# A change to a kernel

A Trainium2 kernel in raw Bass. Each change is traced through the code before it is run; then its result is given, and at the end why.

## The inputs

From the reference program:

~~~python
kernel_name = 'mk_xattn_seq_d2_seqx_r2_52de28'
~~~

The reference program's inputs, by name, type and shape:

~~~text
x: float32 [8, 512, 512]
ctx_1024: float32 [8, 512, 512]
fside_Bx1xSxS2_0: float32 [8, 1, 512, 512]
mask_Bx1x1xS2_ik0: int32 [8, 1, 1, 512]
mask_1x1xSxS_ik0: int32 [1, 1, 512, 512]
L0_xattn_w_q: float32 [512, 1024]
L0_xattn_w_k: float32 [512, 1024]
L0_xattn_w_v: float32 [512, 1024]
L0_xattn_w_o: float32 [1024, 512]
L0_xattn_ln_g: float32 [512]
L0_xattn_ln_b: float32 [512]
L1_xattn_sa_wq: float32 [512, 512]
L1_xattn_sa_bq: float32 [512]
L1_xattn_sa_wk: float32 [512, 512]
L1_xattn_sa_bk: float32 [512]
L1_xattn_sa_wv: float32 [512, 512]
L1_xattn_sa_bv: float32 [512]
L1_xattn_sa_wo: float32 [512, 512]
L1_xattn_sa_bo: float32 [512]
L1_xattn_ca_wq: float32 [512, 512]
L1_xattn_ca_bq: float32 [512]
L1_xattn_ca_wk: float32 [512, 512]
L1_xattn_ca_bk: float32 [512]
L1_xattn_ca_wv: float32 [512, 512]
L1_xattn_ca_bv: float32 [512]
L1_xattn_ca_wo: float32 [512, 512]
L1_xattn_ca_bo: float32 [512]
L1_xattn_ff_w1: float32 [2048, 512]
L1_xattn_ff_b1: float32 [2048]
L1_xattn_ff_w2: float32 [512, 2048]
L1_xattn_ff_b2: float32 [512]
L1_xattn_ln1_g: float32 [512]
L1_xattn_ln1_b: float32 [512]
L1_xattn_ln2_g: float32 [512]
L1_xattn_ln2_b: float32 [512]
L1_xattn_ln3_g: float32 [512]
L1_xattn_ln3_b: float32 [512]
~~~

## The kernel

This version passes the check below. Parts that the changes do not touch are left out, as marked.

~~~python
from contextlib import ExitStack
B, S, D, FF = 8, 512, 512, 2048
P = 128
NT = S // P
KT = D // P
NF = FF // P
AD = 512
NG = AD // P
COL = {"SA": 0, "CA": 12, "FF": 24, "ZERO": 40}
NCOL = 40
CONSTS = 4
WARM = 20
ROW = {"L0": 0, "SA": 1, "CA": 2, "FF": 3}
# ... lines 14 to 23 left out
STAGES = [
    Stage("L0a", 64, "x_t", "x", "half", True, "side", False, 0.0, None, "ZERO"),
    Stage("L0b", 64, "x_t", "half", "x1", True, "side", True, 1e-6, "L0", "ZERO"),
    Stage("SA", 32, "x1", "x1", "x2", False, "mask", True, 1e-5, "SA", "SA"),
    Stage("CA", 32, "x2", "x2", "x3", True, None, True, 1e-5, "CA", "CA"),
]
BLOCK = {"L0a": 0, "L0b": 4, "SA": 8, "CA": 12, "FF": 16}
FF_EPS = 1e-5
STEPS = [
# ... lines 33 to 35 left out
    "X_LO",
    "HEAD_SUM",
    "J_LO",
    "OUT_SUM",
# ... lines 40 to 74 left out
    "W_TAKE", "KEEP_LOAD", "KEEP_HI", "KEEP_LO", "KEEP",
]
SAME = {"LOAD_X", "X_TURN", "X_HI", "X_LO", "LOAD_C", "C_HI", "C_LO", "LOAD_MASK", "ROWMASK", "LOAD_SIDE", "SIDE"}
PLACE = {("L0a", "Q"): 0, ("L0a", "K"): 1, ("L0a", "V"): 2, ("L0a", "O"): 3,
         ("L0b", "Q"): 2, ("L0b", "K"): 0, ("L0b", "V"): 1, ("L0b", "O"): 3,
         ("SA", "Q"): 1, ("SA", "K"): 2, ("SA", "V"): 0, ("SA", "O"): 3,
         ("CA", "Q"): 0, ("CA", "K"): 1, ("CA", "V"): 2, ("CA", "O"): 3,
         ("FF", "U0"): 2, ("FF", "U1"): 0, ("FF", "U2"): 1, ("FF", "U3"): 5,
         ("FF", "D0"): 4, ("FF", "D1"): 6, ("FF", "D2"): 7, ("FF", "D3"): 3}
XS, CS, FBS, YS = (0, 1), (2, 3), (4, 5, 6, 7), (8, 9, 10, 11)
WEIGHTS = {
    "open": [("L0a", "Q", (4, 2, 8, 0), (-39.8, -37, -36, -35), (-29.9, -28.6, 3, 9)),
             ("L0a", "K", (5, 3, 9, 1), (-39, -36.8, -35.8, -34.8), (-29.5, -28.5, 6, 13)),
             ("L0a", "V", (6, 7, 10, 11), (-38, -37.8, -35.6, -35.4), (-28.9, -28.8, 0.5, 1)),
             ("L0a", "O", (10, 11, 8, 9), (4, 5, 7, 8), (11, 12, 14, 15))],
    ("last", 0): [("L0b", "Q", XS + CS, (2, 2, 3, 3), (15, 15.5, 16, 16.5)),
                  ("L0b", "K", XS + CS, (16, 16.5, 17, 17.5), (19, 19.5, 20, 20.5)),
                  ("L0b", "V", XS + CS, (20, 20.5, 21, 21.5), (23, 23.5, 24, 24.5))],
    ("first", 1): [("L0b", "O", YS, (24, 24.5, 25.5, 26), (28, 29, 30, 30.5))],
# ... lines 94 to 102 stand in the diff
    T, ev = STAGES[i].steps, []
    tile, start, every, steps = KEEP_AHEAD[i]
    last = min([first for first, *_ in KEEP_AHEAD.values() if first > tile] + [len(KEPT)])
    for n in range(tile, last):
        for step, after in steps:
            at = start + every * (n - tile) + after
            if at // T == batch:
# ... lines 110 to 124 stand in the diff
        for kt in range(KT):
            tile = (stage, kind, kt)
            if kt < len(loads) and loads[kt] is not None:
                ev.append((loads[kt], "W_LOAD", (tile, buffers[kt]), None, 0, None))
            if splits:
                ev.append((splits[kt], "W_HI", tile, None, 0, None))
                ev.append((splits[kt] + 0.5, "W_LO", tile, None, 0, None))
    return ev
WIDE = {
    "PV": (8.5, 8.5, 10, 10), "HEAD_LO": 10.5, "HEAD_SUM": 11,
# ... lines 135 to 137 left out
    "JOB": {
        ("Q", 0): ((-9.5, -9, -9, -8), -5.5, -5),
        ("Q", 1): ((-1, -1, -1, 0), 1.5, 2),
        ("Q", 2): ((8, 8, 8, 8), 8.5, 10),
        ("Q", 3): ((16.5, 18, 18.5, 18.5), 19, 19.5),
        ("K", 0): ((-4, -3, -3, -2.5), -2, -1.5),
        ("K", 1): ((2, 2.5, 2.5, 3), 4, 4.5),
        ("K", 2): ((10, 10, 11, 11), 11.5, 12),
        ("K", 3): ((19.5, 19.5, 19.5, 19.5), 20.5, 21),
        ("V", 0, 0): ((-5, -5, -5, -5), -4, -3.5),
        ("V", 0, 1): ((-2, -2, -2, -2), -0.5, 1),
        ("V", 1, 0): ((4, 4.5, 6, 6), 7, 8),
        ("V", 1, 1): ((13, 14, 14, 14), 14.5, 15.5),
    },
    "OUT": ((41, 41.5, 41.5, 41.5), (42, 42, 42, 42), (44, 44, 44, 44), (47, 47, 48, 48)),
    "X_HI": (-12.5, -12.5, -12, -11.5),
    "X_LO": (-12, -12, -11, -9.5),
# ... lines 155 to 160 left out
    "OUT_SUM": (42, 43.5, 45, 48.5),
# ... lines 162 to 170 left out
NARROW = {
    "PV": (8, 9, 10, 10), "HEAD_LO": 10.5, "HEAD_SUM": 11,
# ... lines 173 to 175 left out
    "JOB": {
        ("Q", 0): ((-10, -10, -9, -8), -6.5, -5.5),
        ("Q", 1): ((5, 5.5, 7, 7), 8.5, 9),
        ("Q", 2): ((23, 24, 24.5, 24.5), 25, 26),
        ("Q", 3): ((35, 39, 40, 40.5), 43, 43.5),
        ("K", 0): ((-6, -6, -5, -5), -4.5, -4),
        ("K", 1): ((10, 10, 11, 11), 13, 13.5),
        ("K", 2): ((25.5, 25.5, 26, 26.5), 27.5, 28.5),
        ("K", 3): ((42, 43, 43, 43.5), 44.5, 45.5),
        ("V", 0, 0): ((-5, -3, -2, -1), 3.5, 4),
        ("V", 0, 1): ((-1, 0.5, 2.5, 3), 7, 8),
        ("V", 1, 0): ((26.5, 28.5, 29.5, 30.5), 32, 32.5),
        ("V", 1, 1): ((31, 32, 33.5, 34), 40.5, 41),
    },
    "OUT": ((75.5, 75.5, 77.5, 77.5), (78.5, 79.5, 79.5, 79.5), (81.5, 82.5, 83.5, 85.5), (85.5, 85.5, 87, 87)),
    "X_TURN": (-19, -17.5, -16, -14),
    "X_HI": (-19, -17.5, -15.5, -12),
    "X_LO": (-18, -16, -12, -11.5),
# ... lines 194 to 199 left out
    "OUT_SUM": (79.5, 84, 86, 88),
# ... lines 201 to 207 left out
LEAD = {
    "STACK": ((-3, -2.5, -2.5), NARROW["STACK"][1]),
    "JOB": {
        ("Q", 0): ((-7.5, -7.5, -7.5, -7.5), -7, -5.5),
        ("K", 0): ((-7, -7, -6.5, -6), -5, -4),
        ("V", 0, 0): ((-4.5, -4.5, -4.5, -4.5), -4, -3),
        ("V", 0, 1): ((-4.5, -3.5, -3.5, -3.5), -2.5, -1),
# ... lines 215 to 217 left out
    "X_LO": (-10, -9.5, -8.5, -8),
    "LOAD_X": (-16.5, -13.5, -11, -10),
}
FORWARD = {
    "OUT": ((12, 12, 13, 13), (15, 15, 16, 16), (18, 18, 19, 19), (21, 21, 22, 22)),
    "OUT_SUM": (14, 17, 20, 23), "SQUARE": (15, 18, 21, 24), "VAR": (16, 19, 22, 25), "CENTRE": (18, 21, 24, 27),
# ... lines 224 to 226 left out
def timetable(st, table):
    T, NH = st.steps, st.heads
    ev = []
    def add(slot, step, what=0):
        ev.append((slot, step, what))
# ... lines 232 to 239 left out
        for kt in range(NT):
            add(NT * h + table["PV"][kt], "PV", (h, kt))
        steps = ["HEAD_LO", "HEAD_SUM"]
        for step in steps:
# ... lines 244 to 250 left out
        for part, slot in enumerate(parts):
# ... lines 252 to 255 left out
        for part, slot in enumerate(table["OUT"][tt]):
# ... lines 257 to 263 left out
        for step in steps:
# ... lines 265 to 269 left out
def laid(st):
    return st is not None and st.dk == 64
# ... lines 272 to 274 left out
    return step in ("J_HI", "J_LO") and what[:2] == ("V", 0) or step == "JOB" and what[0][:2] == ("V", 0)
# ... lines 276 to 284 left out
def last_batch(st):
    own = timetable(st, table_of(st))
    if st.name == "L0b":
        shift, heads = 32, 8
        late = {}
        for slot, step, what in timetable(STAGES[-1], NARROW):
# ... lines 291 to 296 left out
        keep = lambda step, what: step in ("EXP", "TURN", "P_HI", "P_LO") or step in by_group and what < NG - 1
# ... lines 298 to 303 left out
def own_steps(st, batch=timetable, offs=(-1, 0, 1)):
# ... lines 305 to 309 left out
    st, ev = STAGES[i], []
    for slot, step, what in first_batch(st):
# ... lines 312 to 317 left out
def drain_steps(i):
    st = STAGES[i]
    return [(slot - st.steps, step, what, st, -1, B - 1) for slot, step, what in last_batch(st) if slot >= st.steps]
def in_order(ev, seam=None):
    own = SEAM.get(seam, {})
    name = lambda e: (e[1], e[2], e[3].name if e[3] else None, e[4])
    return [e[1:] for e in sorted(ev, key=lambda e: (own.get(name(e), e[0]), STEPS.index(e[1]), e[4]))]
OPENING = {
    "LOAD_X": (-40, -39.6, -39.4, -39.2), "X_HI": (-30, -29.8, -29.7, -29.6), "X_LO": (-30, -29.8, -29.7, -29.6),
    "LOAD_C": (-38.8, -38.6, -38.4, -38.2), "C_HI": (-29.4, -29.3, -29.2, -29.1), "C_LO": (-28.9, -28.8, -28.7, -28.6),
    "JOB": {("Q", 0): (-29, -29, -29, -29), ("K", 0): (-28.5, -28.5, -28.5, -28.5)},
    "J_HI": {("Q", 0): -29, ("K", 0): -28.4}, "J_LO": {("Q", 0): -28.5, ("K", 0): -28.15},
# ... lines 330 to 332 left out
def aside(what, kt, st):
    return ASIDE.get((what, kt)) if laid(st) else None
def by_columns(stage, kind):
    return stage == "L0a" and kind in "QKV"
def opening():
    ev = []
    for slot, step, what, *rest in lead_steps(0) + [e for e in weight_steps("open") if e[0] < 0]:
        row = OPENING.get(step, {})
        if step == "JOB":
            slot = row[what[0]][what[1]] if what[0] in row else slot
        elif isinstance(row, tuple):
            slot = row[what]
        else:
            slot = row.get(what, slot)
        ev.append((slot, step, what, *rest))
    return ev
def first_pass(i):
    st, ev = STAGES[i], []
# ... lines 351 to 353 left out
    if st.name == "SA":
# ... lines 355 to 362 left out
def middle_pass(i, batch=None):
    return in_order(own_steps(STAGES[i]) + keep_steps(i, batch))
def last_pass(i):
    st = STAGES[i]
    ev = own_steps(st, offs=(-1,)) + own_steps(st, last_batch, (0,))
    if i + 1 < len(STAGES):
        ev += [(e[0] + st.steps,) + e[1:] for e in lead_steps(i + 1)]
    else:
        for tt in range(NT):
            ev += [(st.steps + NARROW[step][tt], step, tt, None, 1, 0) for step in ("LOAD_X", "X_TURN", "X_HI", "X_LO")]
    return in_order(ev + weight_steps(("last", i)) + take_steps(("last", i)) + keep_steps(i, B - 1), ("last", i))
def forward_first_pass():
    T = STAGES[-1].steps
    ev = [(e[0] + T,) + e[1:] for e in drain_steps(len(STAGES) - 1)]
    def add(slot, step, what, at=0):
        ev.append((slot, step, what, None, 0, at))
# ... lines 379 to 384 left out
    for tt in range(NT):
# ... lines 386 to 388 left out
        add(98 + 2 * tt, "X_LO", tt, 1)
        add(96 + tt, "LOAD_RES", tt)
        add(100 + tt, "RES", tt)
    add(95, "LOAD_ROWS", "FF")
    add(106, "SUMS", 0)
    return in_order(ev + weight_steps("ff") + take_steps("ff"), "ff")
# ... lines 395 to 399 left out
def weight_order():
    tiles = []
    for i in range(len(STAGES)):
# ... lines 403 to 406 left out
class Tally:
    def __init__(self, sem, unit=1, credit=0):
        self.sem, self.unit, self.credit = sem, unit, credit
        self.n, self.marks = 0, {}
    def next(self):
        self.n += 1
        return self.n - 1
    def mark(self, name):
        self.marks[name] = self.n - 1
    def marked(self, name):
        return self.marks.get(name)
    def done(self, n):
        return self.unit * (n + 1) + self.credit
class RingTally(Tally):
    def __init__(self, sems, unit=16, credit=0):
        Tally.__init__(self, None, unit, credit)
        self.sems = sems
    def slot(self, n):
# ... lines 425 to 427 left out
    def done(self, n):
        return self.unit * (n // len(self.sems) + 1) + self.credit
def build(nc, x, x_t, ctx_t, side, key_mask, pair_mask, w, rows, cols, out):
    import concourse.bass as bass
    from concourse import mybir
    F32, F32R, I32 = mybir.dt.float32, mybir.dt.float32r, mybir.dt.int32
    ALU, ACT = mybir.AluOpType, mybir.ActivationFunctionType
    BIG = 3.0e38
    FILL = 1.0e30
# ... lines 437 to 443 stand in the diff
        def sem(name):
            return stack.enter_context(nc.semaphore(name))
        W = sb("W", [P, 8, KT, D], F32R)
        R = sb("R", [P, 8, KT, D], F32R)
        cT = R[:, 0:2]
        VAL = R[:, 2:4].rearrange("p a k n -> p (a k n)").rearrange("p (k n) -> p k n", k=NT)
        PT = [R[:, 4 + 2 * i:6 + 2 * i] for i in range(2)]
        xT = sb("xT", [P, 2, KT, S], F32R)
        RAW = sb("RAW", [P, 8, D])
# ... lines 453 to 458 left out
        OT = sb("OT", [P, 2, NG, S], F32R)
        OG = sb("OG", [P, S])
        Y = sb("Y", [P, NT, D])
        ROWS = sb("ROWS", [P, 3, D])
        COLS = sb("COLS", [P, NCOL + NG])
# ... lines 464 to 475 left out
        SPARE = sb("SPARE", [P, D], mybir.dt.bfloat16)
# ... lines 477 to 488 left out
        rows_full = sem("rows_full")
        y_full = [sem(f"y_full{i}") for i in range(NT)]
        y_stored = [sem(f"y_stored{i}") for i in range(NT)]
        const_ready = sem("const_ready")
        ident_ready = sem("ident_ready")
        ident_zero = sem("ident_zero")
        x_hi = sem("x_hi")
        laid_hi = sem("laid_hi")
# ... lines 497 to 503 stand in the diff
        tile_kept = sem("tile_kept")
        w_rest = sem("w_rest")
        cs_hi = sem("cs_hi")
        cs_lo = sem("cs_lo")
        s_full = sem("s_full")
        s_evac = sem("s_evac")
        exp_done = sem("exp_done")
# ... lines 511 to 518 left out
        pv_evac = sem("pv_evac")
        o_hi = sem("o_hi")
        o_lo = sem("o_lo")
        j_full = sem("j_full")
        j_hi = sem("j_hi")
        j_evac = sem("j_evac")
# ... lines 525 to 532 left out
        y_done = sem("y_done")
# ... lines 534 to 536 left out
        y_shifted = sem("y_shifted")
# ... lines 538 to 545 left out
        def w_place(place, part):
            return (W if place < 4 else R)[:, 2 * (place % 4) + part]
        def w_part(stage, kind, part):
            return w_place(PLACE[stage, kind], part)
        def w_tile(stage, kind, part, n):
            return w_part(stage, kind, part)[:, :, n * P:(n + 1) * P] if by_columns(stage, kind) else w_part(stage, kind, part)[:, n]
        def w_staged(stage, kind, buffer):
            return staged(buffer).rearrange("p (k c) -> p k c", k=KT) if by_columns(stage, kind) else staged(buffer)
        def staged(buffer):
            return RAW[:, buffer] if buffer < 8 else Y[:, buffer - 8]
        def f32(ap):
            return ap.bitcast(F32)
        def by_parts(st):
            return st is not None and st.norm and st.dk == 32
        def turned(place):
            return psT[:, place]
        def places(st):
            i = STAGES.index(st)
            order = [what if step == "TURN" else ("R", what) for step, what, *_ in middle_pass(i) if step in ("TURN", "R_TURN")]
# ... lines 565 to 567 left out
        def prob(st, k):
            if k in beside(st):
                return PR[:, 3]
            return PR[:, (k - sum(1 for b in beside(st) if b < k)) % 3]
# ... lines 572 to 574 left out
        def bias_col(st, which, g):
            return COL[st.cols] + (0 if st.cols == "ZERO" else "QKV".index(which) * NG) + g
# ... lines 577 to 582 left out
        def passes(run, settled):
            for i, st in enumerate(STAGES):
# ... lines 585 to 588 left out
                run(last_pass(i), B - 1)
            run(forward_first_pass(), 0)
        order = weight_order()
        where = {what[0]: what[1] for key in WEIGHTS for _, step, what, *_ in weight_steps(key) if step == "W_LOAD"}
        def split_count(tile):
            return 1 + sum(1 for other, n in order.items() if n < order[tile] and on_pool(other) == on_pool(tile))
        def raw_tile(tile):
            n = KEPT.index(tile)
# ... lines 597 to 612 stand in the diff
            holds = {}
            def weight_gone(buffer):
                if buffer in holds:
                    tile = holds.pop(buffer)
                    if tile[0] == "X":
                        sp.wait_ge(laid_lo, tal["laid_lo"].done(tile[1]))
                    elif tile[0] == "C":
                        sp.wait_ge(cs_lo, tal["cs_lo"].done(tile[1]))
# ... lines 621 to 630 left out
            def load_x(src, b, tt):
                i = tal["xs"].next()
                weight_gone(XS[tal["xs"].slot(i)])
# ... lines 634 to 640 left out
                sp.dma_start(xs[:, tal["xs"].slot(i)], dram[src][b, tt * P:(tt + 1) * P, :]).then_inc(
                    tal["xs"].sem_of(i), 16)
            def load_w(tile, buffer):
                stage, kind, kt = tile
# ... lines 645 to 650 left out
                elif buffer in FBS:
                    used = tal["s"].marked(("side", buffer - FBS[0]))
# ... lines 653 to 657 left out
                sp.dma_start(staged(buffer), w[weight_block(stage, kind), kt * P:(kt + 1) * P, :]).then_inc(ws_full[buffer], 16)
            def weight_block(stage, kind):
                return BLOCK[stage] + "QKVO".index(kind) if stage != "FF" else BLOCK[stage] + 4 * "UD".index(kind[0]) + int(kind[1])
            def keep_load(stage, kind, kt):
                if tal["keep"].n:
                    sp.wait_ge(tile_kept, tal["keep"].done(tal["keep"].n - 1))
                n = KEPT.index((stage, kind, kt))
                if n >= KEEP_AHEAD[3][0]:
                    sp.wait_ge(s_evac, tal["s"].done(tal["s"].marked(("side", 0))))
                elif n >= KEEP_AHEAD[2][0]:
                    weight_gone(CS[0])
                    sp.wait_ge(cs_lo, tal["cs_lo"].done(tal["cs_lo"].n - 1))
                    sp.wait_ge(s_evac, tal["s"].done(tal["s"].marked("wide")))
                sp.dma_start(raw_tile((stage, kind, kt)), w[weight_block(stage, kind), kt * P:(kt + 1) * P, :]).then_inc(tile_full, 16)
# ... lines 672 to 692 stand in the diff
                weight_gone(CS[tal["cs"].slot(i)])
                if ring_of_two:
                    sp.wait_ge(cs_lo, tal["cs_lo"].done(n - 2))
                elif n >= NT:
                    sp.wait_ge(cs_lo, tal["cs_lo"].done(n - NT))
                sp.dma_start(cs[:, tal["cs"].slot(i)], ctx_t[b, tt * P:(tt + 1) * P, :]).then_inc(
                    tal["cs"].sem_of(i), 16)
            def load_res(res, b, tt):
# ... lines 701 to 708 left out
            def load_rows(name):
                if name == "L0":
                    sp.wait_ge(tile_kept, tal["keep"].done(tal["keep"].n - 1))
                    sp.dma_start(COLS[:, 0:NCOL], cols).then_inc(rows_full, 16)
                for k in range(1 if name == "L0" else 0, 3):
                    sp.dma_start(ROWS[:, k], rows[ROW[name], k:k + 1, :].to_broadcast([P, D])).then_inc(rows_full, 16)
            def run(steps, batch):
                for step, k, st, off, at in steps:
                    b = data(st, batch + off if at is None else at)
                    if step == "MAX":
                        tal["s"].next()
                        if st.bias:
                            tal["s"].mark(("side", k % NT))
                        if st.dk == 64:
                            tal["s"].mark("wide")
# ... lines 724 to 741 stand in the diff
                        load_aside("X", k, aside("X", k, st), b)
                    elif step == "LOAD_X":
                        load_x("x3" if st is None else st.src, b, k)
                    elif step == "LOAD_C" and aside("C", k, st):
                        load_aside("C", k, aside("C", k, st), b)
                    elif step == "LOAD_C":
                        load_c(b, k, not laid(st))
                    elif step == "LOAD_MASK":
                        last = tal["side_ready"].marked(NT - 1)
                        if last is not None:
                            sp.wait_ge(side_ready, tal["side_ready"].done(last))
                        sp.dma_start(ROWS[:, 0].bitcast(I32), key_mask[b, 0, 0:1, :].to_broadcast([P, S])).then_inc(
                            mask_full, 16)
                    elif step in ("LOAD_SIDE", "LOAD_PAIR"):
                        i = tal["side"].next()
                        weight_gone(FBS[k])
                        last = tal["s"].marked(("side", k))
                        if last is not None:
                            sp.wait_ge(s_evac, tal["s"].done(last))
# ... lines 761 to 767 left out
                    elif step == "STORE":
                        which, ready = (("shifted", y_shifted) if by_parts(st) else ("y_done", y_done) if st.norm else
# ... lines 770 to 783 left out
            def ff_stores(b):
                for tt in range(NT):
                    store("out", "y_done", y_done, b, tt)
# ... lines 787 to 797 left out
        def _(pe):
            tal = dict(xs=RingTally(xs_full), laid_lo=Tally(laid_lo, credit=NT), cs_lo=Tally(cs_lo, credit=2), s=Tally(s_evac, credit=2),
                       exp=Tally(exp_done), spread=Tally(r_spread), t=Tally(t_evac, credit=2), pv=Tally(pv_evac, credit=1),
                       o_lo=Tally(o_lo, credit=1), j=Tally(j_evac, credit=2), stack=Tally(stacked, unit=3),
                       u=Tally(h_full, credit=2), h=Tally(h_lo, credit=4), acc=Tally(acc_evac, credit=NT))
            split_seen, taken = [0, 0], set()
            pe.sem_inc(h_used, 4)
            pe.wait_ge(ident_ready, 1)
            for _ in range(WARM):
                nc.tensor.transpose(psV[:, 0:P], ID[:, :], ID[:, :])
            pe.wait_ge(qs_zero, 1)
            def three(dst, a, b, first=True, last=True):
                nc.tensor.matmul(dst, a[0], b[0], start=first, stop=False)
                nc.tensor.matmul(dst, a[0], b[1], start=False, stop=False)
                return nc.tensor.matmul(dst, a[1], b[0], start=False, stop=last)
            def parts(t, kt, cols):
                return [t[:, p, kt, cols] for p in range(2)]
            def w_parts(stage, kind, kt, cols):
                return [w_part(stage, kind, p)[:, kt, cols] for p in range(2)]
# ... lines 817 to 825 stand in the diff
                    split_seen[by] = count
                    pe.wait_ge(w_rest if by else w_lo, count)
            def x_turn(tt):
                i = tal["xs"].next()
                n = tal["j"].next()
                tal["j"].mark(("x", tt))
                pe.wait_ge(tal["xs"].sem_of(i), tal["xs"].done(i))
                pe.wait_ge(j_evac, tal["j"].done(n - 2))
                for kt in range(KT):
                    mm = nc.tensor.transpose(psJ[:, n % 2, kt * P:(kt + 1) * P],
                                             xs[:, tal["xs"].slot(i), kt * P:(kt + 1) * P], ID[:, :])
                mm.then_inc(j_full, 1)
            place = {st.name: places(st) for st in STAGES}
            def score(st, k, first):
                h, qt = divmod(k, NT)
                n = tal["s"].next()
                if qt == 0:
                    if first and st.name == "SA" and h < 2:
# ... lines 844 to 855 left out
            def turn_place(st, what):
                tal["t"].next()
                last = tal["t"].marked(("place", place[st.name][what]))
                if last is not None:
                    pe.wait_ge(t_evac, tal["t"].done(last))
                tal["t"].mark(("place", place[st.name][what]))
                return turned(place[st.name][what])
            def turn(st, k):
# ... lines 864 to 869 left out
                tal["t"].mark(("turned", k))
            def turn_reciprocals(st, g):
                i = tal["spread"].next()
                pe.wait_ge(r_spread, tal["spread"].done(i))
                dst = turn_place(st, ("R", g))
# ... lines 875 to 877 left out
            def values(st, h, kt):
                dk = st.dk
                if kt == 0:
                    n = tal["pv"].next()
                    pe.wait_ge(t_evac, tal["t"].done(tal["t"].marked(("turned", NT * h + NT - 1))))
                    pe.wait_ge(pv_evac, tal["pv"].done(n - 1))
                if h % (st.heads // 2) == 0 and kt % 2 == 0:
                    made = tal["j"].marked(("V", h // (st.heads // 2), kt // 2))
                    pe.wait_ge(j_evac, tal["j"].done(made))
# ... lines 887 to 892 left out
            def job(st, name, part, first):
                src = cT if st.context else xT
                if part == 0:
                    n = tal["j"].next()
                    tal["j"].mark(name)
                    if name == ("Q", 0) and not laid(st) or name in (("K", 0), ("V", 0, 0), ("V", 0, 1)) and not st.context:
                        pe.wait_ge(j_evac, tal["j"].done(tal["j"].marked(("x", NT - 1))))
                    if name == ("OUT", 0):
                        pe.wait_ge(o_lo, tal["o_lo"].done(tal["o_lo"].marked(NG - 1)))
                    pe.wait_ge(j_evac, tal["j"].done(n - 2))
                n = tal["j"].n - 1
                assert tal["j"].marked(name) == n
                kind, last = name[0], part == KT - 1
                if name == ("Q", 0) and laid(st):
                    pe.wait_ge(laid_lo, tal["laid_lo"].done(tal["laid_lo"].marked(part)))
                if name == ("K", 0) and st.context:
                    pe.wait_ge(cs_lo, tal["cs_lo"].done(tal["cs_lo"].marked(part)))
                if name in (("V", 0, 0), ("V", 0, 1)) and st.context and part < 2:
                    pe.wait_ge(cs_lo, tal["cs_lo"].done(tal["cs_lo"].marked(2 * part + 1)))
                if first and by_columns(st.name, kind[0]):
                    if part == 0:
                        for tile in (2 * name[1], 2 * name[1] + 1) if kind == "V" else (name[1],):
                            need_weight(st.name, kind, tile)
                elif first:
                    for kt in (range(2 * (part % 2), 2 * (part % 2) + 2) if kind == "V" else [part]):
                        need_weight(st.name, kind[0], kt)
                if kind in "QK":
                    cols = slice(name[1] * P, (name[1] + 1) * P)
                    data = xT if kind == "Q" else src
                    mm = three(psJ[:, n % 2], w_parts(st.name, kind, part, cols), parts(data, part, slice(0, S)), part == 0, last)
                elif kind == "OUT":
                    tile = slice(name[1] * P, (name[1] + 1) * P)
                    mm = three(psJ[:, n % 2], parts(OT, part, tile), w_parts(st.name, "O", part, slice(0, D)), part == 0, last)
                else:
                    half, which = AD // 2, part // 2
                    tile = slice((2 * name[2] + which) * P, (2 * name[2] + which + 1) * P)
                    for kt in (0, 1) if part % 2 == 0 else (2, 3):
                        mm = three(psJ[:, n % 2, which * half:(which + 1) * half], parts(src, kt, tile),
                                   w_parts(st.name, "V", kt, slice(name[1] * half, (name[1] + 1) * half)), kt == 0, kt == KT - 1)
                if last:
                    mm.then_inc(j_full, 1)
            acc = [psT[:, 0], psT[:, 1], psT[:, 2], psV[:, :]]
            def up(f, first=False):
                n = tal["u"].next()
                if f == 0:
                    pe.wait_ge(j_evac, tal["j"].done(tal["j"].marked(("x", NT - 1))))
# ... lines 939 to 941 left out
                for kt in range(KT):
                    if first:
                        need_weight("FF", f"U{f // 4}", kt)
                    mm = three(psS[:, n % 2], w_parts("FF", f"U{f // 4}", kt, slice((f % 4) * P, (f % 4 + 1) * P)),
                               parts(xT, kt, slice(0, S)), kt == 0, kt == KT - 1)
                mm.then_inc(u_full, 1)
            def down_tile(f, tt, n):
                h = [t[:, n % 4, tt * P:(tt + 1) * P] for t in (HH, HL)]
                return three(acc[tt], h, w_parts("FF", f"D{f // 4}", f % 4, slice(0, D)), f == 0, f == NF - 1)
            def down(f, first=False):
# ... lines 952 to 957 left out
                if first and f == 0:
                    pe.wait_ge(t_evac, tal["t"].done(tal["t"].n - 1))
                    pe.wait_ge(pv_evac, tal["pv"].done(tal["pv"].n - 1))
                if first:
                    need_weight("FF", f"D{f // 4}", f % 4)
# ... lines 963 to 965 left out
            def down_last(count):
                seen = [tal["h"].next() for _ in range(count)]
# ... lines 968 to 973 left out
            def run(steps, batch):
                for step, k, st, off, at in steps:
# ... lines 976 to 984 left out
                    elif step == "X_LO" and laid(st):
# ... lines 986 to 988 left out
                        tal["laid_lo"].mark(k)
# ... lines 990 to 993 left out
                    elif step == "C_LO":
                        tal["cs_lo"].next()
                        tal["cs_lo"].mark(k)
                    elif step == "GROUP_LO":
                        tal["o_lo"].next()
                        tal["o_lo"].mark(k)
# ... lines 1000 to 1003 left out
            def settled(st):
                need_weight(st.name, "O", KT - 1)
            passes(run, settled)
            def ff():
# ... lines 1008 to 1016 left out
            for _ in range(B - 2):
                ff()
# ... lines 1019 to 1029 left out
        def _(act):
            tal = dict(xs=RingTally(xs_full), cs=RingTally(cs_full), t=Tally(t_full), t_own=Tally(t_evac, credit=2), s=Tally(s_evac, credit=2), pv=Tally(pv_full),
                       o_lo=Tally(o_lo, credit=1), pv_evac=Tally(pv_evac, credit=1), j=Tally(j_full),
                       stack=Tally(stacked, unit=3), u=Tally(u_full), h=Tally(h_lo, credit=4),
                       j_evac=Tally(j_evac, credit=2), rstd=Tally(rstd), square=Tally(y_square, credit=1))
# ... lines 1035 to 1039 left out
            def weight_hi(stage, kind, kt):
                buffer = where[stage, kind, kt]
                loads[buffer] += 1
                last = tal["j"].marked(("OUT", NT - 1))
                if kind == "O" and last is not None:
                    act.wait_ge(j_full, tal["j"].done(last))
                act.wait_ge(ws_full[buffer], 16 * loads[buffer])
                nc.scalar.activation(w_tile(stage, kind, 0, kt), w_staged(stage, kind, buffer), ACT.Copy).then_inc(w_hi, 1)
            def keep_hi(tile):
# ... lines 1049 to 1054 stand in the diff
                nc.scalar.activation(xT[:, 0, :, tt * P:(tt + 1) * P],
                                     psJ[:, n % 2].rearrange("p (k t) -> p k t", k=KT), ACT.Copy).then_inc(x_hi, 1)
            def loaded(ring, buffer):
                if buffer:
                    loads[buffer] += 1
                    act.wait_ge(ws_full[buffer], 16 * loads[buffer])
                    return staged(buffer)
                i = tal[ring].next()
                act.wait_ge(tal[ring].sem_of(i), tal[ring].done(i))
                return staged((XS if ring == "xs" else CS)[tal[ring].slot(i)])
# ... lines 1065 to 1068 left out
            def projection_hi(st, name):
                n = tal["j"].next()
                tal["j"].mark(name)
                kind, g = name[0], name[1]
                used = tal["stack"].marked("group")
                if kind == "Q" and used is not None:
                    act.wait_ge(stacked, tal["stack"].done(used))
                act.wait_ge(j_full, tal["j"].done(n))
                if kind in "QK":
                    col = bias_col(st, kind, g)
                    nc.scalar.activation(QK[:, 2 * "QK".index(kind)], psJ[:, n % 2], ACT.Identity,
# ... lines 1080 to 1082 left out
            def head_lo(st, h):
                dk, j = st.dk, h % st.per_group
                n = tal["pv"].next()
                act.wait_ge(pv_full, tal["pv"].done(n))
# ... lines 1087 to 1090 left out
            place = {st.name: places(st) for st in STAGES}
            def group_hi(st, g):
                last = tal["j"].marked(("OUT", NT - 1))
                if g == 0 and last is not None:
                    act.wait_ge(j_full, tal["j"].done(last))
                col = bias_col(st, "V", g)
                act.wait_ge(t_evac, tal["t_own"].done(tal["t_own"].marked(("R", g))))
                nc.scalar.activation(OT[:, 0, g], OG[:, :], ACT.Identity, bias=COLS[:, col:col + 1]).then_inc(o_hi, 1)
            def exponential(st, k):
                n = tal["s"].next()
                act.wait_ge(s_evac, tal["s"].done(n))
                h, qt = divmod(k, NT)
                g, j = divmod(h, st.per_group)
                nc.scalar.activation(prob(st, k), prob(st, k), ACT.Exp, bias=MN[:, k % 8:k % 8 + 1], scale=-1.0,
                                     accum_out=row_sums(st, SM, g)[:, qt, j:j + 1]).then_inc(exp_done, 1)
            def prob_hi(st, k):
                h, qt = divmod(k, NT)
# ... lines 1108 to 1110 left out
                nc.scalar.activation(PT[h % 2][:, 0, :, qt * P:(qt + 1) * P],
                                     turned(place[st.name][k]).rearrange("p (k t) -> p k t", k=NT),
                                     ACT.Copy).then_inc(t_hi, 1)
            def square(tt):
                n = tal["square"].next()
                act.wait_ge(y_square, tal["square"].done(n - 1))
                act.wait_ge(j_evac, tal["j_evac"].done(tal["j_evac"].marked(tt)))
                nc.scalar.activation(SPARE[:, :], Y[:, tt], ACT.Square, bias=TOT[:, tt:tt + 1], scale=-float(D),
# ... lines 1119 to 1124 left out
            def relu(f):
# ... lines 1126 to 1129 left out
                nc.scalar.activation(HF[:, n % 4], psS[:, n % 2], ACT.Relu,
                                     bias=COLS[:, COL["FF"] + f:COL["FF"] + f + 1]).then_inc(h_full, 1)
            def run(steps, batch):
                for step, k, st, off, at in steps:
# ... lines 1134 to 1137 left out
                    elif step == "PASS":
                        tal["t"].next()
                        tal["t_own"].next()
                        tal["t_own"].mark(("R", k))
                    elif step == "X_HI":
                        if laid(st):
                            laid_hi_part(k, aside("X", k, st))
                        else:
                            x_hi_part(k)
                    elif step == "C_HI":
                        context_hi(k, aside("C", k, st))
                    elif step == "W_HI":
# ... lines 1150 to 1155 stand in the diff
                        tal["pv_evac"].next()
                    elif step == "GROUP_HI":
                        group_hi(st, k)
                    elif step == "J_HI":
                        projection_hi(st, k)
                    elif step == "OUT_SUM":
                        tal["j"].next()
                        tal["j"].mark(("OUT", k))
                        tal["j_evac"].next()
                        tal["j_evac"].mark(k)
                    elif step == "J_LO" or step == "X_LO" and not laid(st):
                        tal["j_evac"].next()
# ... lines 1168 to 1173 left out
                    elif step == "STACK" and k[1] == 2:
                        tal["stack"].next()
                        if k[0] % st.per_group == st.per_group - 1:
                            tal["stack"].mark("group")
# ... lines 1178 to 1183 left out
            for _ in range(B - 2):
# ... lines 1185 to 1191 left out
        def _(dve):
            tal = dict(x_hi=Tally(x_hi, credit=2), w_hi=Tally(w_hi), cs_hi=Tally(cs_hi), s=Tally(s_full), exp=Tally(exp_done),
                       t_hi=Tally(t_hi), t=Tally(t_full), pv_half=Tally(pv_half), pv_own=Tally(pv_evac, credit=1), o_hi=Tally(o_hi),
                       j=Tally(j_full), j_hi=Tally(j_hi), j_own=Tally(j_evac, credit=2),
                       acc_own=Tally(acc_evac, credit=NT), mask=Tally(mask_full, unit=16), side=RingTally(side_full),
                       side_ready=Tally(side_ready), y=RingTally(y_full), res=Tally(res_ready), rstd=Tally(rstd),
                       y_sum=Tally(y_sum), mask_ready=Tally(mask_ready), mv=Tally(mv_ready), gain=Tally(y_gain), centred=Tally(y_centred),
                       h=Tally(h_full, credit=2), used=Tally(h_used, credit=4), hi=Tally(h_hi))
# ... lines 1200 to 1202 left out
            nc.vector.memset(COLS[:, NCOL:NCOL + NG], 0.0).then_inc(const_ready, 1)
            dve.sem_inc(s_evac, 2)
            dve.sem_inc(t_evac, 2)
            dve.sem_inc(pv_evac, 1)
            dve.sem_inc(j_evac, 2)
# ... lines 1208 to 1211 left out
            def x_lo_part(tt):
# ... lines 1213 to 1217 left out
                nc.vector.tensor_tensor(lo, psJ[:, n % 2].rearrange("p (k t) -> p k t", k=KT), f32(hi),
                                        ALU.subtract).then_inc(j_evac, 1)
# ... lines 1220 to 1224 left out
            def weight_lo(stage, kind, kt):
                n = tal["w_hi"].next()
                assert n == order[stage, kind, kt]
                dve.wait_ge(w_hi, tal["w_hi"].done(n))
                nc.vector.tensor_tensor(w_tile(stage, kind, 1, kt), w_staged(stage, kind, where[stage, kind, kt]),
                                        f32(w_tile(stage, kind, 0, kt)), ALU.subtract).then_inc(w_lo, 1)
# ... lines 1231 to 1236 left out
            def centre(tt):
# ... lines 1238 to 1242 left out
                tal["gain"].mark(tt)
            def normalise(tt):
                n = tal["rstd"].next()
                dve.wait_ge(rstd, tal["rstd"].done(n))
                dve.wait_ge(y_gain, tal["gain"].done(tal["gain"].marked(tt)))
                nc.vector.scalar_tensor_tensor(out=Y[:, tt], in0=Y[:, tt], scalar=RD[:, tt:tt + 1], in1=ROWS[:, 2],
                                               op0=ALU.mult, op1=ALU.add).then_inc(y_done, 1)
            def largest(st, k, first):
                n = tal["s"].next()
                if (st.bias == "side" or first and st.bias) and k < NT:
                    i = tal["side_ready"].marked(k)
# ... lines 1254 to 1262 left out
            def projection_lo(st, name):
# ... lines 1264 to 1268 left out
                if kind in "QK":
                    col, qk = bias_col(st, kind, g), 2 * "QK".index(kind)
                    nc.vector.scalar_tensor_tensor(
                        out=QK[:, qk + 1], in0=psJ[:, n % 2], scalar=COLS[:, col:col + 1], in1=f32(QK[:, qk]),
                        op0=ALU.add, op1=ALU.subtract).then_inc(j_evac, 1)
                else:
                    nc.vector.tensor_tensor(value_part(st, name, 1), projected(st, n), f32(value_part(st, name, 0)),
                                            ALU.subtract).then_inc(j_evac, 1)
            def head_sum(st, h):
# ... lines 1278 to 1282 left out
                nc.vector.tensor_tensor(og, psV[0:dk], og, ALU.add).then_inc(pv_evac, 1)
            place = {st.name: places(st) for st in STAGES}
# ... lines 1285 to 1288 left out
            def scale_group(st, g):
                n = tal["t"].next()
                dve.wait_ge(t_full, tal["t"].done(n))
                dve.wait_ge(pv_evac, tal["pv_own"].done(tal["pv_own"].n - 1))
                nc.vector.tensor_tensor(OG[:, :], turned(place[st.name]["R", g]), OG[:, :], ALU.mult).then_inc(t_evac, 1)
# ... lines 1294 to 1300 left out
            def out_sum(st, tt):
# ... lines 1302 to 1305 left out
                dve.wait_ge(j_full, tal["j"].done(n))
# ... lines 1307 to 1311 left out
                if by_parts(st):
                    nc.vector.tensor_tensor_reduce(out=Y[:, tt], in0=psJ[:, n % 2], in1=Y[:, tt], scale=1.0, scalar=0.0,
                                                   op0=ALU.add, op1=ALU.add, accum_out=TOT[:, tt:tt + 1]).then_inc(j_evac, 1)
                else:
                    nc.vector.tensor_tensor(Y[:, tt], psJ[:, n % 2], Y[:, tt], ALU.add).then_inc(j_evac, 1)
# ... lines 1317 to 1366 left out
            def run(steps, batch):
                for step, k, st, off, at in steps:
# ... lines 1369 to 1411 left out
                    elif step == "NORM" and not by_parts(st):
                        if st.norm:
                            normalise(k)
                        else:
                            dve.wait_ge(j_evac, tal["j_own"].done(tal["j_own"].marked(k)))
# ... lines 1417 to 1457 left out
        def _(pool):
            tal = dict(recip=Tally(recip_done), y=RingTally(y_full), mv=Tally(mv_ready), var=Tally(var_eps),
                       j=Tally(j_evac, credit=2), s=Tally(s_full), spread=Tally(r_spread), t=Tally(t_full), pieces=Tally(stacked),
                       res=Tally(res_ready), rstd=Tally(rstd), square=Tally(y_square, credit=1), scaled=Tally(y_scaled),
                       shifted=Tally(y_shifted), cs_hi=Tally(cs_hi), cs_lo=Tally(cs_lo, credit=2), w_hi=Tally(w_hi), weights=Tally(w_rest), tile=Tally(tile_lo),
# ... lines 1463 to 1465 left out
            def settle(shifts):
                sems = dict(spread=r_spread, pieces=stacked, res=res_ready, rstd=rstd, shifted=y_shifted, cs_lo=cs_lo,
# ... lines 1468 to 1498 left out
            def deviation_of_squares(tt, eps):
# ... lines 1500 to 1503 left out
                nc.gpsimd.tensor_scalar(VE[:, tt:tt + 1], SQ[:, tt:tt + 1], float(D) ** -3, eps, ALU.mult, ALU.add).then_inc(var_eps, 1)
# ... lines 1505 to 1523 left out
            def weight_lo(stage, kind, kt):
# ... lines 1525 to 1530 left out
                nc.gpsimd.tensor_tensor(w_tile(stage, kind, 1, kt), w_staged(stage, kind, where[stage, kind, kt]),
                                        f32(w_tile(stage, kind, 0, kt)), ALU.subtract).then_inc(w_rest, 1)
            def keep_lo(tile):
                settle(False)
                pool.wait_ge(tile_hi, KEPT.index(tile) + 1)
# ... lines 1536 to 1538 left out
            def shift_rows(tt):
# ... lines 1540 to 1543 left out
                nc.gpsimd.tensor_tensor(Y[:, tt], Y[:, tt], ROWS[:, 2], ALU.add).then_inc(y_shifted, 1)
            def clear_stack(half):
                pool.wait_ge(s_full, tal["s"].done(tal["s"].marked(("stack", half))))
# ... lines 1547 to 1549 left out
            def stack_piece(st, h, piece):
                if piece == 0:
                    if h % st.per_group == 0:
                        split = tal["j"].marked(("K", h // st.per_group))
                        pool.wait_ge(j_evac, tal["j"].done(split))
# ... lines 1555 to 1565 left out
            def spread(st, g):
# ... lines 1567 to 1569 left out
                if tal["t"].marked("beside") is not None:
                    pool.wait_ge(t_full, tal["t"].done(tal["t"].marked("beside")))
# ... lines 1572 to 1653 left out
        cut = slice(half * h, (half + 1) * h)
        blocks += [l0("w_q")[:, cut], l0("w_k")[:, cut], l0("w_v")[:, cut], l0("w_o")[cut, :]]
    for i, kind in enumerate("QKV"):
# ... lines 1657 to 1689 left out
~~~

## The check

Each version is built for the chip and then run in the instruction-level simulator with its race detector on. The run must end, and the outputs must be finite and agree with the reference within bounds. A version can fail by a data race, a semaphore race, a deadlock, NaN or inf, wrong values, a read of memory that it has not written, or a refusal by the build. The simulator fills memory that was never written with NaN and refuses most reads of bytes that still belong to an earlier tile.

## Change 1, to the kernel above

~~~diff
--- before.py
+++ after.py
@@ -94,9 +94,9 @@
 }
 KEPT = [(stage, kind, kt) for stage, kinds in (("SA", "QKVO"), ("CA", "QKVO"), ("FF", ("U0", "U1", "U2", "U3", "D0", "D1", "D2", "D3")))
         for kind in kinds for kt in range(KT)]
-KEEP_AHEAD = {0: (0, 14, 7, (("KEEP_LOAD", 0), ("KEEP_HI", 2), ("KEEP_LO", 3), ("KEEP", 5))),
-              2: (32, 64 + 4, 21.25, (("KEEP_LOAD", 0), ("KEEP_HI", 3), ("KEEP_LO", 5), ("KEEP", 9))),
-              3: (50, 64 + 4, 21.25, (("KEEP_LOAD", 0), ("KEEP_HI", 3), ("KEEP_LO", 5), ("KEEP", 9)))}
+KEEP_AHEAD = {0: (0, 18, 7, (("KEEP_LOAD", 0), ("KEEP_HI", 2.5), ("KEEP_LO", 4), ("KEEP", 6))),
+              2: (32, 64 + 9.5, 21.25, (("KEEP_LOAD", 0), ("KEEP_HI", 3), ("KEEP_LO", 4), ("KEEP", 8))),
+              3: (50, 64 + 7, 21.25, (("KEEP_LOAD", 0), ("KEEP_HI", 2.5), ("KEEP_LO", 4.5), ("KEEP", 11.5)))}
 def keep_steps(i, batch):
     if i not in KEEP_AHEAD:
         return []
@@ -110,15 +110,15 @@
                 ev.append((at % T, step, KEPT[n], None, 0, 0))
     return ev
 TAKES = {
-    ("last", 1): [("SA", "Q", 16), ("SA", "K", 20), ("SA", "V", 21.5)],
+    ("last", 1): [("SA", "Q", 15), ("SA", "K", 19.2), ("SA", "V", 20.7)],
     ("first", 2): [("SA", "O", 26)],
-    ("last", 2): [("CA", "Q", 41.5), ("CA", "K", 44), ("CA", "V", 46)],
+    ("last", 2): [("CA", "Q", 40.7), ("CA", "K", 43.2), ("CA", "V", 44.7)],
     ("first", 3): [("CA", "O", 26)],
-    ("last", 3): [("FF", "U0", 41.5), ("FF", "U1", 44), ("FF", "U2", 46), ("FF", "D0", 46.5)],
-    "ff": [("FF", "D1", 68), ("FF", "U3", 72), ("FF", "D2", 72.5), ("FF", "D3", 88)],
+    ("last", 3): [("FF", "U0", 40.7), ("FF", "U1", 43.2), ("FF", "U2", 44.7), ("FF", "D0", 44.9)],
+    "ff": [("FF", "D1", 66.8), ("FF", "U3", 70.7), ("FF", "D2", 70.9), ("FF", "D3", 90)],
 }
 def take_steps(key):
-    return [(slot, "W_TAKE", (stage, kind, kt), None, 0, None) for stage, kind, slot in TAKES.get(key, []) for kt in range(KT)]
+    return [(slot, "W_TAKE", (stage, kind), None, 0, None) for stage, kind, slot in TAKES.get(key, [])]
 def weight_steps(key):
     ev = []
     for stage, kind, buffers, loads, splits in WEIGHTS.get(key, []):
@@ -437,7 +437,7 @@
     dram = {"x": x, "x_t": x_t, "out": out}
     for name in ("half", "x1", "x2", "x3"):
         dram[name] = nc.dram_tensor(name, (B, S, D), F32, kind="Internal").ap()
-    kept = nc.dram_tensor("kept", (len(KEPT), 2, P, D), F32, kind="Internal").ap()
+    kept = nc.dram_tensor("kept", (len(KEPT) // KT, 2, P, KT, D), F32, kind="Internal").ap()
     with ExitStack() as stack:
         def sb(name, shape, dt=F32):
             return stack.enter_context(nc.sbuf_tensor(name, shape, dt))
@@ -497,7 +497,7 @@
         laid_lo = sem("laid_lo")
         w_hi = sem("w_hi")
         w_lo = sem("w_lo")
-        w_taken = [[sem(f"w_taken{i}_{kt}") for kt in range(KT)] for i in range(8)]
+        w_taken = [sem(f"w_taken{i}") for i in range(8)]
         tile_full = sem("tile_full")
         tile_hi = sem("tile_hi")
         tile_lo = sem("tile_lo")
@@ -597,16 +597,16 @@
             return ROWS[:, 2] if n < KEEP_AHEAD[2][0] else RAW[:, CS[0]] if n < KEEP_AHEAD[3][0] else RAW[:, FBS[0]]
         def keeping(tile):
             return ROWS[:, 1:3] if KEPT.index(tile) < KEEP_AHEAD[2][0] else f32(QS[:, :, 2])
-        def take_count(tile):
-            place, last = PLACE[tile[:2]], KEPT.index(tile)
-            return 16 * sum(1 for other in KEPT[:last + 1] if PLACE[other[:2]] == place and other[2] == tile[2])
+        def take_count(stage, kind):
+            kinds = [tile[:2] for tile in KEPT[::KT]]
+            return 16 * sum(1 for other in kinds[:kinds.index((stage, kind)) + 1] if PLACE[other] == PLACE[stage, kind])
         block = stack.enter_context(nc.Block())
         @block.sync
         def _(sp):
             tal = dict(xs=RingTally(xs_full), x_hi=Tally(x_hi, credit=2), laid_lo=Tally(laid_lo, credit=NT), cs=RingTally(cs_full),
                        cs_lo=Tally(cs_lo, credit=2), s=Tally(s_evac, credit=2), side=RingTally(side_full),
                        side_ready=Tally(side_ready), y=RingTally(y_stored, credit=16), y_norm=Tally(y_norm),
-                       y_done=Tally(y_done), shifted=Tally(y_shifted), j=Tally(j_evac, credit=2), pv=Tally(pv_evac, credit=1),
+                       y_done=Tally(y_done), shifted=Tally(y_shifted),
                        tile=Tally(tile_lo), keep=Tally(tile_kept, unit=16))
             for tt in range(NT):
                 sp.sem_inc(y_stored[tt], 16)
@@ -672,21 +672,8 @@
             def keep(tile):
                 sp.wait_ge(tile_lo, tal["tile"].done(tal["tile"].next()))
                 tal["keep"].next()
-                sp.dma_start(kept[KEPT.index(tile)].rearrange("h p c -> p h c"), keeping(tile)).then_inc(tile_kept, 16)
-            def take(tile):
-                place = PLACE[tile[:2]]
-                sp.wait_ge(tile_kept, tal["keep"].done(KEPT.index(tile)))
-                if place < 4:
-                    before = {v: k for k, v in PLACE.items() if k[0] == STAGES[[st.name for st in STAGES].index(tile[0]) - 1 if tile[0] != "FF" else -1].name}[place]
-                    last = {"Q": ("Q", NG - 1), "K": ("K", NG - 1), "V": ("V", 1, 1), "O": ("OUT", NT - 1)}[before[1]]
-                    sp.wait_ge(j_evac, tal["j"].done(tal["j"].marked(last)))
-                elif place == 4:
-                    sp.wait_ge(j_evac, tal["j"].done(max(tal["j"].marked(("K", NG - 1)), tal["j"].marked(("V", 1, 1)))))
-                else:
-                    sp.wait_ge(pv_evac, tal["pv"].done(tal["pv"].marked(14 if place == 6 else 15)))
-                both = (W if place < 4 else R)[:, 2 * (place % 4):2 * (place % 4) + 2]
-                sp.dma_start(f32(both[:, :, tile[2]]), kept[KEPT.index(tile)].rearrange("h p c -> p h c")).then_inc(
-                    w_taken[place][tile[2]], 16)
+                kind, kt = divmod(KEPT.index(tile), KT)
+                sp.dma_start(kept[kind, :, :, kt].rearrange("h p c -> p h c"), keeping(tile)).then_inc(tile_kept, 16)
             def load_c(b, tt, ring_of_two):
                 n = tal["cs_lo"].next()
                 i = tal["cs"].next()
@@ -724,18 +711,10 @@
                     elif step in ("SIDE", "PAIR"):
                         tal["side_ready"].next()
                         tal["side_ready"].mark(k)
-                    elif step in ("J_LO", "OUT_SUM") or step == "X_LO" and not laid(st):
-                        tal["j"].next()
-                        tal["j"].mark(("OUT", k) if step == "OUT_SUM" else k)
-                    elif step == "HEAD_SUM":
-                        tal["pv"].next()
-                        tal["pv"].mark(k)
                     elif step == "KEEP_LOAD":
                         keep_load(*k)
                     elif step == "KEEP":
                         keep(k)
-                    elif step == "W_TAKE":
-                        take(k)
                     elif step == "W_LOAD":
                         load_w(*k)
                     elif step == "LOAD_X" and aside("X", k, st):
@@ -817,9 +796,9 @@
             def need_weight(stage, kind, kt):
                 tile = (stage, kind, kt)
                 if tile in KEPT:
-                    if tile not in taken:
-                        taken.add(tile)
-                        pe.wait_ge(w_taken[PLACE[stage, kind]][kt], take_count(tile))
+                    if (stage, kind) not in taken:
+                        taken.add((stage, kind))
+                        pe.wait_ge(w_taken[PLACE[stage, kind]], take_count(stage, kind))
                     return
                 count, by = split_count(tile), on_pool(tile)
                 if count > split_seen[by]:
@@ -1049,6 +1028,14 @@
                 act.wait_ge(tile_full, 16 * (KEPT.index(tile) + 1))
                 hi = keeping(tile)[:, 0]
                 nc.scalar.activation(hi.bitcast(F32R), raw_tile(tile), ACT.Copy).then_inc(tile_hi, 1)
+            def take(stage, kind):
+                place, n = PLACE[stage, kind], KEPT.index((stage, kind, 0))
+                act.wait_ge(tile_kept, 16 * (n + KT))
+                if place == 3:
+                    act.wait_ge(j_full, tal["j"].done(tal["j"].marked(("OUT", NT - 1))))
+                both = (W if place < 4 else R)[:, 2 * (place % 4):2 * (place % 4) + 2]
+                act.dma_start(f32(both).rearrange("p h k c -> p h (k c)"),
+                              kept[n // KT].rearrange("h p k c -> p h (k c)")).then_inc(w_taken[place], 16)
             def x_hi_part(tt):
                 n = tal["j"].next()
                 act.wait_ge(j_full, tal["j"].done(n))
@@ -1150,6 +1137,8 @@
                         weight_hi(*k)
                     elif step == "KEEP_HI":
                         keep_hi(k)
+                    elif step == "W_TAKE":
+                        take(*k)
                     elif step == "HEAD_LO":
                         head_lo(st, k)
                     elif step == "HEAD_SUM":
~~~

### Trace

1. Hunks in order.
 - `KEEP_AHEAD`: new starts and offsets for the staging of 64 weight tiles.
 - `TAKES`: new slots. `take_steps` emits one event per (stage, kind), not four.
 - `kept`: reshaped from (64, 2, P, D) to (16, 2, P, KT, D).
 - `w_taken`: 8 semaphores, not 32. `take_count` now takes (stage, kind).
 - SP: loses `take`, the tallies `j` and `pv`, and their branches. `keep` writes into `kept[kind, :, :, kt]`.
 - PE: `need_weight` waits once per matrix.
 - ACT: gains `take`, a DMA of a whole place (W or R), and a `W_TAKE` branch.

2. Keep timing. Is tile n stored before tile n+1 is loaded? Stage 0 loads at 18 + 7n and keeps 6 later, and 6 < 7. Tile 0 is loaded at 18 and kept at 24; tile 1 at 25 and 31; tile 31 at 235 and 241. L0a has 8 batches of 32 slots, so 241 < 256. Stage 2 handles tiles 32 to 49: first load 73.5, last load 73.5 + 17 * 21.25 = 434.75, last keep 442.75 < 512. Stage 3 handles tiles 50 to 63: first load 71, last load 347.25, last keep 358.75. Each KEEP falls before the next KEEP_LOAD, and `keep_load` waits `tile_kept` for the previous store. So only one increment of 16 is in flight, and the raw and hi/lo staging buffers are not refilled early. KEEP_HI < KEEP_LO < KEEP holds in all three rows.

3. Layout. `kind, kt = divmod(KEPT.index(tile), KT)` with KEPT ordered kind then kt: tile 5 gives (1, 1), tile 63 gives (15, 3). The destination `kept[kind, :, :, kt]` is (2, P, D), rearranged to (P, 2, D), equal to `keeping(tile)`. The take reads `kept[n // KT]`, (2, P, KT, D), as p h (k c), giving [128, 2, 2048]. Its destination `both` is [128, 2, 4, 512] and flattens to the same shape. Row kt*P+p lands at `[p, part, kt]`, where `w_parts` reads it. Both sides are fp32 through bitcast, so there is no cast, and an ACT-issued DMA is hardware-generated, which the Trainium skill allows for plain copies. Partitions lead on both sides.

4. Are the stored bytes complete when read? The take waits `16 * (n + KT)`. SA Q: 64. D3, n = 60: 1024, the full count of 64 keeps. SA and CA tiles are complete in L0a, before any take. FF U0 to U3 and the first two D0 tiles are kept in SA, and the rest by slot 358.75 of CA, while the first FF take is in CA's last batch, from 448 on. The wait closes DRAM read-after-write and does not hold ACT on a keep issued later.

5. The removed waits are the main question: what keeps the DMA from overwriting weights that PE still reads? `projection_hi` on ACT has `act.wait_ge(j_full, tal["j"].done(n))`, and `j_full` is attached to the last matmul of a job. ACT issues later DMAs only after that wait. So each take into places 0 to 2 needs the last J_HI of the place's previous owner earlier on ACT.
 - SA Q, place 1, held L0b V: J_HI of ("V",1,1) is at 14.5, take at 15.
 - SA K, place 2, held L0b Q: J_HI 19, take 19.2.
 - SA V, place 0, held L0b K: J_HI 20.5, take 20.7.

6. The same for NARROW.
 - CA Q, place 0, held SA V: J_HI 40.5, take 40.7.
 - CA K, place 1, held SA Q: J_HI 43, take 43.2.
 - CA V, place 2, held SA K: J_HI 44.5, take 44.7.
 - FF U0, place 2, held CA V: 40.5 against 40.7. U1, place 0, held CA Q: 43 against 43.2. U2, place 1, held CA K: 44.5 against 44.7.
 All follow by 0.2. The `SEAM` table may move events and is left out; nothing printed shows a moved J_HI.

7. Place 3. The previous reader is OUT, whose ACT tally is marked at OUT_SUM. NARROW's last OUT_SUM is 88, that is 24 in the next stage, before the take of CA O at 26; before D3 the last OUT_SUM is FORWARD's, 64 + 23 = 87, and its take is at 90; both takes follow the mark, and `take` waits `j_full` for it explicitly. SA O at 26 follows L0b's drain, if that is timed like the late NARROW table; the exact lines are left out.

8. R places. D0 takes place 4, which is `cT`. Its readers are K and V of CA: J_HI at 44.5 for ("K",3) and 40.5 for ("V",1,1), take at 44.9. PE jobs complete in order. D1 takes place 6, `PT[0]`, last read by PV of head 14. `head_lo` waits `pv_full`, at 4 * 14 + 10.5 = 66.5, take at 66.8. U3, place 5, is `VAL`, and D2, place 7, is `PT[1]`; head 15's HEAD_LO is at 70.5, takes at 70.7 and 70.9. The line that increments `pv_full` is left out; its wait in `head_lo` precedes reading PV's result. All old hi and lo writers precede those matmuls, so write-after-write closes along the same chain.

9. Does ACT's own earlier writing of a place race with its DMA? An issue order alone would not finish it. The PE chain does: PE consumed the hi and lo parts before incrementing `j_full` or `pv_full`, and ACT waited on that.

10. `w_taken` counts. Place 0 receives SA V, CA Q, FF U1: waits 16, 32, 48. Place 3 receives SA O, CA O, D3: 16, 32, 48. Place 6 receives D1 alone: 16. Each later take follows PE's use of the previous one, and PE waited for the previous full count, so two transfers never share a semaphore in flight. The first `need_weight` covers the whole matrix, and the one DMA fills all four kt.

11. Deadlock. Could ACT's new wait depend on something ACT must still do? `tile_kept` needs KEEP_HI on ACT, long past by step 4. The `j_full` wait for OUT is on a job already passed at OUT_SUM in the order. PE waits on `w_taken` for the next stage's jobs. Those come after the takes: for example NARROW ("Q",0) at 64 - 10 = 54 against 43.2 for CA K, the latest of Q and K. No cycle appears.

12. Removed SP tallies. Printed SP code that stays uses none of the removed ones. Some SP lines are left out, so a leftover use cannot be excluded. 24 semaphores go away, and SBUF is unchanged.

13. Weighing. The riskiest access is ACT's DMA over W place 0 at 40.7, with no explicit wait on its reader. `act.wait_ge(j_full, tal["j"].done(n))` in the J_HI at 40.5 closes it. Counts, shapes and the order of keeps agree. The forecast is that the version passes, with the leftover risk in the unprinted seam order.

Verdict before the run: it passes the check (chance of passing: 86 in 100).

### Result

The version passed the check.

## Why change 1 passed

A near version failed with a data race:

~~~text
RaceCondition: Single-core race (core 0)
WRITE(ROWS) without proper synchronization with prior op WRITE(ROWS) that updates tile_full to 16, but this WRITE only waited on tile_full >= 0. Both are SDMA packets (numbered per (queue, engine) ring, over the whole run, in the order their producers registered them): prior is packets on HWDGE queue of SP (qSPDynamicHW) engines 0,1,2,3,4,5,6,7,8,9,10,11,12,13,14,15 (#37 on engine 0); current is packets on HWDGE queue of SP (qSPDynamicHW) engines 0,1,2,3,4,5,6,7,8,9,10,11,12,13,14,15 (#39 on engine 0): same ring (engine 0), but no packet from #37 up to (not including) #39 carries DMB or WB, an [cut]
[cut]
~~~

From that version to this one:

~~~diff
--- before.py
+++ after.py
@@ -95,5 +95,5 @@
 KEPT = [(stage, kind, kt) for stage, kinds in (("SA", "QKVO"), ("CA", "QKVO"), ("FF", ("U0", "U1", "U2", "U3", "D0", "D1", "D2", "D3")))
         for kind in kinds for kt in range(KT)]
-KEEP_AHEAD = {0: (0, 21, 6.75, (("KEEP_LOAD", 0), ("KEEP_HI", 7), ("KEEP_LO", 8.5), ("KEEP", 17.5))),
+KEEP_AHEAD = {0: (0, 18, 7, (("KEEP_LOAD", 0), ("KEEP_HI", 2.5), ("KEEP_LO", 4), ("KEEP", 6))),
               2: (32, 64 + 9.5, 21.25, (("KEEP_LOAD", 0), ("KEEP_HI", 3), ("KEEP_LO", 4), ("KEEP", 8))),
               3: (50, 64 + 7, 21.25, (("KEEP_LOAD", 0), ("KEEP_HI", 2.5), ("KEEP_LO", 4.5), ("KEEP", 11.5)))}
~~~

The easiest place to break is the single staging row of the early weight tiles. For n below 32 `raw_tile` returns `ROWS[:, 2]`, and `keep_load` orders a refill only through `if tal["keep"].n:` and the wait on `tile_kept`. That wait covers the stores already issued. It protects a refill only if KEEP of tile n comes before KEEP_LOAD of tile n+1 on SP.

In this version tile 0 is loaded at 18 and kept at 24, and tile 1 is loaded at 25. The tally is then 1, so SP waits for `tile_kept` at 16. That store waited for `tile_lo`, which follows `tile_hi`, which follows `tile_full`, so the first load has landed and been read. The line is `0: (0, 18, 7, ... ("KEEP", 6))`, since 6 is less than 7.

The near version loads tile 0 at 21, tile 1 at 27.75 and tile 2 at 34.5, but keeps tile 0 only at 38.5. Its second load therefore finds a tally of 0 and waits for nothing. The message says so: a WRITE of ROWS against the WRITE that takes `tile_full` to 16, having waited only for `tile_full >= 0`. The pair is likely the loads of tiles 0 and 1. The same ring gives no order between these two writes, as both the message and the Trainium skill page on DMA state.

The trace in hindsight. The forecast was right. Step 2 decided the place the near version exposes: it recounted 18, 24, 25 and tied the `tile_kept` wait to the order of KEEP before the next KEEP_LOAD. Steps 5 to 8 closed the other real risk, that ACT's DMA overwrites weights still in use, through the `j_full` and `pv_full` waits. Steps 5 and 7 rest on the unprinted parts of `last_batch` for L0b, steps 5 and 6 on the unprinted `SEAM` table, and step 8 on the unprinted increment of `pv_full`; step 12 leaves open unprinted uses of the removed tallies. The pass settles those doubts for this build in the simulator. The chip was not run.

To carry over. When a timetable of a one-slot staging buffer is changed, and the refill waits only for stores already issued, check that the store offset is smaller than the spacing between loads, starting with the first two tiles, where the tally may still be zero.
